# A change to a kernel

A Trainium2 kernel in raw Bass. Each change is traced through the code before it is run; then its result is given, and at the end why.

## The inputs

The reference program's inputs, by name, type and shape:

~~~text
x: float32 [6250, 128]
src: int32 [100000]
dst: int32 [100000]
edge_attr_128: float32 [100000, 128]
edge_type_8: int32 [100000]
L0_gnn_W: float32 [128, 128]
L0_gnn_b: float32 [128]
L0_gnn_We: float32 [128, 128]
L0_gnn_be: float32 [128]
L1_gnn_q_w: float32 [128, 128]
L1_gnn_q_b: float32 [128]
L1_gnn_k_w: float32 [128, 128]
L1_gnn_v_w: float32 [128, 128]
L1_gnn_out_w: float32 [128, 128]
L1_gnn_out_b: float32 [128]
L1_gnn_g1: float32 [128]
L1_gnn_b1: float32 [128]
L1_gnn_lin1_w: float32 [512, 128]
L1_gnn_lin1_b: float32 [512]
L1_gnn_lin2_w: float32 [128, 512]
L1_gnn_lin2_b: float32 [128]
L1_gnn_g2: float32 [128]
L1_gnn_b2: float32 [128]
L2_gnn_W1: float32 [8, 128, 256]
L2_gnn_root1: float32 [128, 256]
L2_gnn_b1: float32 [256]
L2_gnn_W2: float32 [8, 256, 128]
L2_gnn_root2: float32 [256, 128]
L2_gnn_b2: float32 [128]
L3_gnn_Wq: float32 [128, 128]
L3_gnn_bq: float32 [128]
L3_gnn_Wk: float32 [128, 128]
L3_gnn_bk: float32 [128]
L3_gnn_Wv: float32 [128, 128]
L3_gnn_bv: float32 [128]
L3_gnn_Wskip: float32 [128, 128]
L3_gnn_bskip: float32 [128]
L3_gnn_Wgate: float32 [256, 128]
L3_gnn_Wfuse: float32 [128, 128]
~~~

## The kernel

This version passes the check below. Parts that the changes do not touch are left out, as marked.

~~~python
from contextlib import ExitStack
import concourse.bass as bass
from concourse import mybir
P = 128
D = 128
N = 6250
E = 100000
NW = 50
NP = NW * P
REST = N - (N // P) * P
LASTW = N // P
T = 832
TB = 7
TA = TB * P
EP, EC = 125, E // 125
RELS = 8
# ... lines 17 to 19 left out
HID = 256
# ... lines 21 to 29 left out
X = mybir.AxisListType.X
class Chain:
    def __init__(self, eng, sem):
        self.eng, self.sem, self.n = eng, sem, 0
    def step(self, ins):
        ins.then_inc(self.sem, 1)
        self.n = self.n + 1
        self.eng.wait_ge(self.sem, self.n)
# ... lines 38 to 50 left out
def windows_of(nc, g, engine, first, count=4, at=TA, top=NW - 1):
    _, values = nc.values_load_multi_w_load_instructions(
        g.rows[0:1, bass.ds(first + at, count)], engines=(engine,), min_val=0, max_val=top,
        skip_runtime_bounds_check_because="tile_tables clamps every entry to this range")
    return values
# ... lines 56 to 64 left out
class Stage:
# ... lines 66 to 71 left out
    def sb(self, name, shape, dt=F32):
        return self.ctx.enter_context(self.nc.sbuf_tensor(f"{self.name}_{name}", shape, dt))
    def ps(self, name, shape=(P, 512), dt=F32):
        return self.ctx.enter_context(self.nc.psum_tensor(f"{self.name}_{name}", list(shape), dt))
def survey(nc, g, sem, a):
# ... lines 77 to 79 left out
    with Stage(nc, "sv") as st:
# ... lines 81 to 84 left out
        digit, junk = st.sb("digit", [EP, EC], BF16), st.sb("junk", [EP, EC], BF16)
        below, edge = st.sb("below", [EP, NW + 1]), st.sb("edge", [EP, NW])
        junks = st.sb("junks", [EP, 2, EC], BF16)
        first = st.sb("first", [P, NW + 1])
        cnti = st.sb("cnti", [P, NW], I32)
        ntile, begin, end, base, tmp, final, size = (
            st.sb(k, [P, NW]) for k in ("ntile", "begin", "end", "base", "tmp", "final", "size"))
        pairs, ahead = st.sb("pairs", [NW, NW]), st.sb("ahead", [NW, NW])
        mine, sums, wide = st.sb("mine", [NW, 1]), st.sb("sums", [NW, 2]), st.sb("wide", [NW, 2, NW])
        each, past = st.sb("each", [P, TB, NW]), st.sb("past", [P, TB, NW])
        spare, order = st.sb("spare", [P, NW]), st.sb("order", [P, 1])
# ... lines 96 to 103 left out
        dv, fell, flagged, counted, counts_in, totalled = (
# ... lines 105 to 107 left out
        with nc.Block() as block:
# ... lines 109 to 159 left out
            def _(dve):
                c = Chain(dve, dv)
                nc.vector.memset(g.x[:, LASTW * D:], 0.0).then_inc(x_rest, 1)
# ... lines 163 to 192 left out
                nc.vector.tensor_reduce(falls[:, :], fall[:, :], X, ALU.add).then_inc(fell, 1)
# ... lines 194 to 212 left out
                c.step(nc.vector.tensor_tensor(pairs[:, :], ahead[:, :], ntile[0:NW, :], ALU.mult))
                nc.vector.tensor_reduce(sums[:, 0:1], pairs[:, :], X, ALU.add)
                c.step(nc.vector.tensor_reduce(sums[:, 1:2], ahead[:, :], X, ALU.add))
                nc.vector.tensor_scalar(wide[:, 0, :], g.ident[0:NW, 0:NW], sums[:, 0:1], None, ALU.mult)
                nc.vector.tensor_scalar(wide[:, 1, :], g.ident[0:NW, 0:NW], sums[:, 1:2], None, ALU.mult).then_inc(ranked, 1)
                dve.wait_ge(spread_out, 1)
                nc.vector.tensor_copy(begin[:, :], ps[:, 128:128 + NW])
                c.step(nc.vector.tensor_copy(tmp[:, :], ps[:, 128 + NW:128 + 2 * NW]))
# ... lines 221 to 226 stand in the diff
                                                      ALU.mult, ALU.add))
                c.step(nc.vector.tensor_scalar(tmp[:, :], g.iota[:, 0:NW], float(NW - 1), None, ALU.subtract))
                tiles = g.tile_f[:, :].unsqueeze(2).broadcast_to([P, TB, NW])
                c.step(nc.vector.tensor_tensor(each[:, :, :], begin[:, :].unsqueeze(1).broadcast_to([P, TB, NW]), tiles,
# ... lines 231 to 252 left out
def tables(nc, g, sem, a, early, scratch):
    W = 16
    GR = EC // W
    B8 = TB + 1
    K = NW // 5
# ... lines 258 to 264 left out
    with Stage(nc, "tb") as st:
# ... lines 266 to 271 left out
        less, var, rstd, shift = (st.sb(k, [P, NW]) for k in ("less", "var", "rstd", "shift"))
        nsrc, rstd2, shift2 = (st.sb(k, [P, NW]) for k in ("nsrc", "rstd2", "shift2"))
        junk = scratch[:, 0:4 * D].rearrange("p (b f) -> p b f", b=4)
        hn = scratch[:, 4 * D:24 * D].rearrange("p (b w f) -> p b w f", b=4, w=5)
        ps = st.ps("ps")
        pt = [st.ps("pt0"), st.ps("pt1")]
        (dv, built, counted, squared, evened, rooted, scaled, normed, asked, answered, scaled2, sent_a, sent_d,
         laid, turned, taken, keyed, kept, out) = (
            sem("tb_" + k) for k in ("dv", "built", "counted", "squared", "evened", "rooted", "scaled", "normed",
# ... lines 281 to 289 left out
        with nc.Block() as block:
            @block.sync
            def _(sp):
# ... lines 293 to 299 left out
                sp.dma_start(g.rows[:, :], g.rows_d).then_inc(out, 16)
                sp.wait_ge(out, 64)
                sp.wait_ge(keyed, 1)
                for b in range(TB):
                    n = min(P, T - b * P)
                    sp.dma_start(view(g.keys_d.tensor, P + b * P * P, [[P, n], [1, P]]), keys[0:n, b, :]).then_inc(kept, 16)
                    sp.dma_start(view(g.local_d.tensor, b * P * P, [[P, n], [1, P]]), local[0:n, b, :]).then_inc(kept, 16)
                sp.dma_start(view(g.keys_d.tensor, 0, [[P, 1], [1, P]]), pads[:, :]).then_inc(kept, 16)
# ... lines 308 to 332 left out
            def _(act):
# ... lines 334 to 342 left out
                for v in range(NW):
                    nc.scalar.activation(g.h[:, v * D:(v + 1) * D], g.x[:, v * D:(v + 1) * D], ACT.Relu,
                                         bias=shift[:, v:v + 1], scale=rstd[:, v:v + 1]).then_inc(normed, 1)
# ... lines 346 to 359 left out
                for k in BY_ACT:
                    if turn_of[k]:
                        act.wait_ge(hn_out[slot[k]], 16 * turn_of[k])
                    for v in range(5 * k, 5 * k + 5):
                        nc.scalar.activation(hn[:, slot[k], v % 5, :], g.x[:, v * D:(v + 1) * D], ACT.Relu,
                                             bias=shift2[:, v:v + 1], scale=rstd2[:, v:v + 1]).then_inc(sent_a, 1)
# ... lines 366 to 383 left out
            def _(dve):
# ... lines 385 to 393 left out
                for i in range(GR):
                    if i >= 2:
                        dve.wait_ge(counted, i - 1)
                    cols = slice(i * W, (i + 1) * W)
# ... lines 398 to 404 left out
                    if i == LAY:
                        dve.wait_ge(got[1], 16 * B8)
                        dl, keep = rawf[:, :, 1, :], ok[:, :, :]
# ... lines 408 to 471 left out
def sort_edges(nc, g, sem, src, dst, etype, attr):
    LO, HI = P, NW
    S = 4
    with Stage(nc, "so") as st:
# ... lines 476 to 480 left out
        count, total, base = (st.sb(k, [EP, P]) for k in ("count", "total", "base"))
        before = st.sb("before", [EP, EP])
# ... lines 483 to 487 left out
        sent = [[sem(f"so_sent{k}{s}") for s in range(S)] for k in range(2)]
        fetched = [sem(f"so_fetched{s}") for s in range(S)]
        kept = [sem(f"so_kept{s}") for s in range(S)]
        with nc.Block() as block:
# ... lines 492 to 512 left out
            def _(dve):
                with dve.If(dve.value_load(g.unsorted[0:1, 0:1], min_val=0, max_val=E) > 0):
# ... lines 515 to 521 left out
                    for turn in range(2):
# ... lines 523 to 532 left out
                        first = c.n
# ... lines 534 to 545 left out
                        first = c.n
# ... lines 547 to 569 left out
            def _(pool):
                with pool.If(pool.value_load(g.unsorted[0:1, 0:1], min_val=0, max_val=E) > 0):
                    nc.gpsimd.iota(pay[:, :, 3:4], [[1, EC], [0, 1]], base=0, channel_multiplier=EC).then_inc(staged, 1)
                    def stage(i, s):
                        nc.gpsimd.tensor_copy(idx_s[:, s:s + 1], posi[:, bass.ds(i * S + s, 1)]).then_inc(staged, 1)
                    for turn in range(2):
                        pool.wait_ge(numbered, turn + 1)
                        with pool.Fori(0, EC // S) as i:
                            for s in range(S):
                                stage(i, s)
                                nc.gpsimd.tensor_copy(pay_s[:, s, :], pay[:, bass.ds(i * S + s, 1), :]
                                                      .rearrange("p one k -> p (one k)")).then_inc(staged, 1)
                            pool.wait_ge(staged, 2 * turn * EC + 2 * S * (i + 1) + 1)
                            pool.nop(nofuse=True)
                            for s in range(S):
                                pool.indirect_dma_start(g.pass_d[turn],
                                                        bass.IndirectOffsetOnAxis(idx_s[:, s:s + 1], 0),
                                                        pay_s[:, s, :], None).then_inc(sent[turn][s], 16)
                            for s in range(S):
                                pool.wait_ge(sent[turn][s], 16 * (i + 1))
# ... lines 590 to 592 left out
                    with pool.Fori(0, EC // S) as i:
# ... lines 594 to 597 left out
                        for s in range(S):
                            pool.indirect_dma_start(frow[:, s, :], None, attr,
                                                    bass.IndirectOffsetOnAxis(idx_s[:, s:s + 1], 0)).then_inc(fetched[s], 16)
                        for s in range(S):
# ... lines 602 to 620 stand in the diff
    def x_of(self, v):
# ... lines 622 to 627 stand in the diff
            if self.biases[k] is not None:
                sp.dma_start(self.bias[:, k * D:(k + 1) * D], self.biases[k].partition_broadcast(P)).then_inc(self.ld, 16)
    def prepare(self, dve):
        nc = self.nc
        c = Chain(dve, self.dv)
        nc.vector.memset(self.eps[:, :], EPS)
        for k in range(3):
            if self.biases[k] is None:
                nc.vector.memset(self.bias[:, k * D:(k + 1) * D], 0.0)
        dve.wait_ge(self.ld, 16 * self.loads)
# ... lines 638 to 658 stand in the diff
        act.nop(nofuse=True)
        nc.scalar.activation(self.junk[:, :], self.x_of(v), ACT.Identity,
                             accum_out=self.total[:, :]).then_inc(self.squared, 1)
        act.wait_ge(self.squared, 3 * k + 1)
# ... lines 663 to 665 left out
        nc.scalar.activation(self.junk[:, :], self.x_of(v), ACT.Square, bias=self.less[:, :],
                             accum_out=self.var[:, :]).then_inc(self.squared, 1)
        act.wait_ge(self.squared, 3 * k + 3)
        nc.scalar.activation(self.rstd[:, :], self.var[:, :], ACT.Sqrt, bias=self.eps[:, :],
                             scale=1.0 / D).then_inc(self.rooted, 1)
    def scales(self, dve, k):
        nc = self.nc
        dve.wait_ge(self.rooted, k + 1)
# ... lines 674 to 699 stand in the diff
        if not first:
            pe.wait_ge(self.biased, k)
            pe.wait_ge(self.queried, k)
        self.nc.tensor.matmul(self.po[:, 0:3 * D], self.ht[:, :], self.w[:, :], start=True, stop=True) \
            .then_inc(self.projected, 1)
    def add_bias(self, dve, k, first=False):
        v = self.window(mybir.EngineType.DVE, k)
        dve.wait_ge(self.projected, k + 1)
        self.nc.vector.tensor_tensor(self.query_of(v), self.po[:, 2 * D:3 * D], self.bias[:, 2 * D:],
                                     ALU.add).then_inc(self.queried, 1)
        if not first:
            dve.wait_ge(self.stored, 16 * k)
        self.nc.vector.tensor_tensor(self.vk[:, :], self.po[:, 0:2 * D], self.bias[:, 0:2 * D],
                                     ALU.add).then_inc(self.biased, 1)
def gather_nodes(nc, g, sem, name, table, index, coef, weights, biases, scale, queries):
    R = 32
# ... lines 716 to 718 left out
    with Stage(nc, name) as st:
        rows = st.sb("rows", [P, R, D])
        sel = st.sb("sel", [P, V, G, P])
        ps = [st.ps(f"ps{b}") for b in range(B)]
        nodes = Nodes(nc, g, sem, st, name, weights, biases, False, scale, queries)
        gathered = [sem(f"{name}_g{r}") for r in range(R // G)]
        sel_made, summed, added = sem(name + "_sel"), sem(name + "_summed"), sem(name + "_added")
        with nc.Block() as block:
            @block.gpsimd
            def _(pool):
                for t in range(MOST):
                    n = t // G
                    if t >= R and t % G == 0:
                        pool.wait_ge(summed, t - R + G)
                    pool.indirect_dma_start(rows[:, t % R, :], None, table, bass.IndirectOffsetOnAxis(index[:, t:t + 1], 0)) \
                        .then_inc(gathered[n % (R // G)], 16)
            @block.sync
# ... lines 736 to 743 stand in the diff
                nodes.land(sp)
            @block.scalar
            def _(act):
                act.wait_ge(nodes.ready, 1)
# ... lines 748 to 754 stand in the diff
                pe.wait_ge(nodes.ready, 1)
                for t in range(T):
                    n, i, r = t // G, t // S, t % S
                    if t % G == 0:
# ... lines 759 to 773 left out
            def _(dve):
# ... lines 775 to 792 left out
                nodes.prepare(dve)
                make_sel(0)
                make_sel(1)
                for n in range(T // G):
                    i, q = n // (S // G), n % (S // G)
                    if n + 2 < T // G:
                        make_sel(n + 2)
                    for s in range(G):
                        add(n * G + s)
# ... lines 802 to 808 stand in the diff
                    nodes.scales(dve, k)
                    nodes.join(dve, k)
                    nodes.add_bias(dve, k)
def gather_first(nc, g, sem, a, queries, own):
    R = 16
    G = 4
    B = 4
    H = 8
# ... lines 817 to 820 left out
    DVE_, ACT_, SP_ = mybir.EngineType.DVE, mybir.EngineType.Activation, mybir.EngineType.SP
    with Stage(nc, "l0e") as st:
        rows = st.sb("rows", [P, R, 2 * D])
# ... lines 824 to 829 left out
        deg, both, part, more, has = (st.sb("deg", [P, 1]), st.sb("both", [P, 2]), st.sb("part", [P, 2]), st.sb("more", [P, 1]),
# ... lines 831 to 835 left out
        rstd, shift = st.sb("rstd", [P, 1]), st.sb("shift", [P, 1])
        junk, hc, ht = st.sb("junk", [P, D]), st.sb("hc", [P, D]), st.sb("ht", [P, D])
        vk, prod = st.sb("vk", [P, 2 * D]), st.sb("prod", [P, D])
# ... lines 839 to 851 left out
        def reach(eng, one, value):
            if not isinstance(value, int) or value > 0:
                eng.wait_ge(one, value)
        def cols(v, n=D):
            return bass.ds(v * n, n)
        with nc.Block() as block:
# ... lines 858 to 865 left out
            def _(sp):
                def keep_x(k):
                    if here(k):
                        v = window_of(nc, g, SP_, k)
                        sp.wait_ge(x_done, k + 1)
                        sp.dma_start(g.stash_d[:, cols(v)], g.x[:, cols(v)]).then_inc(x_kept, 16)
                def keep_turned(k):
                    if here(k):
                        v = window_of(nc, g, SP_, k)
                        sp.wait_ge(moved, k + 1)
                        sp.dma_start(g.stash_d[:, bass.ds(v * D + NP, D)], ht[:, :]).then_inc(ht_kept, 16)
                def store(k):
                    if here(k):
                        v = window_of(nc, g, SP_, k)
                        sp.wait_ge(halved, k + 1)
                        sp.dma_start(g.pair_d[bass.ds(v * P, P), :], vk[:, :]).then_inc(stored, 16)
                def steps(features):
                    def rows_of(i):
                        first = windows_of(nc, g, SP_, R * i, R, 0, E - P)
                        for r in range(R):
                            e0 = first[r]
                            reach(sp, summed, R * (i - 1) + r + 1)
                            sp.dma_start(rows[:, r, D:2 * D], features[bass.ds(e0, P), :]).then_inc(loaded[r], 16)
# ... lines 889 to 915 left out
            def _(act):
# ... lines 917 to 951 left out
                def norm(k):
                    v = window_of(nc, g, ACT_, k)
                    act.wait_ge(scaled, 2 * k + 2)
                    reach(act, turned, k)
                    act.nop(nofuse=True)
                    nc.scalar.activation(hc[:, :], g.x[:, cols(v)], ACT.Relu, bias=shift[:, :],
                                         scale=rstd[:, :]).then_inc(normed, 1)
# ... lines 959 to 1053 left out
            def _(dve):
                c = Chain(dve, dv)
                def add(t, s, w):
                    dve.wait_ge(summed, t + 1)
                    reach(dve, added, t)
                    one = acc[:, bass.ds(w * W0, W0)]
# ... lines 1060 to 1074 left out
                def count(k, v):
# ... lines 1076 to 1106 left out
                def leave(k, v):
# ... lines 1108 to 1111 left out
                    nc.vector.tensor_copy(vk[:, :], pv[:, 0:2 * D]).then_inc(halved, 1)
                    dve.wait_ge(queried, k + 1)
                    dve.wait_ge(halved, k + 1)
                    nc.vector.tensor_tensor(prod[:, :], q, vk[:, D:], ALU.mult).then_inc(multiplied, 1)
                    dve.wait_ge(multiplied, k + 1)
                    nc.vector.tensor_reduce(own[:, cols(v, H)], prod[:, :].rearrange("p (h d) -> p h d", h=H),
                                            X, ALU.add).then_inc(scored, 1)
# ... lines 1119 to 1166 left out
def after_first(nc, g, sem):
    W0 = 2 * D + RELS
    acc3 = g.acc0[:, :].rearrange("p (w f) -> p w f", f=W0)
    with Stage(nc, "l0b") as st:
        pc = st.ps("pc")
        dv, restored, lined = (sem("l0b_" + k) for k in ("dv", "restored", "lined"))
        with nc.Block() as block:
# ... lines 1174 to 1178 left out
            def _(dve):
# ... lines 1180 to 1184 left out
                c.step(nc.vector.tensor_copy(g.rel[:, late], g.late[:, 1, :]))
                nc.vector.tensor_copy(g.count[:, :].rearrange("p (w f) -> p w f", f=RELS), acc3[:, :, 2 * D:])
                nc.vector.scalar_tensor_tensor(g.msg_i[:, :], g.src_i[:, :], float(RELS), g.rel[:, :], ALU.mult, ALU.add)
                dve.wait_ge(lined, 1)
                nc.vector.tensor_scalar(g.lead[:, :], pc[:, 0:NS], g.tile_f[:, 0:1], None, ALU.is_equal)
                nc.vector.tensor_scalar(g.rest[:, :], pc[:, 0:NS], g.tile_f[:, 0:1], None, ALU.not_equal)
class Outputs:
# ... lines 1192 to 1202 stand in the diff
        self.po = st.ps("o_po")
        (self.ld, self.halved, self.clamped, self.capped, self.shared, self.evened, self.turned, self.moved, self.mixed,
         self.biased, self.gated, self.acted, self.apart, self.weighed, self.done, self.sent) = (
            sem(f"l3o_{k}") for k in ("ld", "halved", "clamped", "capped", "shared", "evened", "turned", "moved", "mixed",
                                      "biased", "gated", "acted", "apart", "weighed", "done", "sent"))
# ... lines 1208 to 1215 stand in the diff
        sp.dma_start(self.wg[:, :], a["L3_gnn_Wgate"][0:P, :]).then_inc(sent, 16)
# ... lines 1217 to 1228 stand in the diff
        if k < NW:
            v = windows_of(self.nc, self.g, mybir.EngineType.SP, k + P // 2, count=1, at=2 * TA, top=LASTW - 1)[0]
            sp.wait_ge(self.done, k + 1)
            sp.dma_start(self.out[bass.ds(v * P, P), :], self.res[:, k % 2, :]).then_inc(self.sent, 16)
            return
        if k == NW:
            sp.wait_ge(self.sent, 16 * NW)
        v = LASTW - 1 + k - NW
        rows = min(P, N - v * P)
        sp.wait_ge(self.done, k + 1)
        sp.dma_start(self.out[v * P:v * P + rows, :], self.res[0:rows, k % 2, :]).then_inc(self.sent, 16)
    def land(self, sp):
        sp.wait_ge(self.sent, 16 * self.EACH)
    def share(self, act, k):
        nc = self.nc
        v = self.window(mybir.EngineType.Activation, k)
        act.wait_ge(self.shared, k + 1)
        if k >= 1:
            act.wait_ge(self.mixed, k)
        for h in range(self.H):
            at = h * (D // self.H)
            act.nop(nofuse=True)
            ins = nc.scalar.activation(self.z[:, at:at + D // self.H], self.acc[:, self.part(v, at, D // self.H)],
# ... lines 1252 to 1255 left out
    def move(self, act, k):
        act.wait_ge(self.turned, k + 1)
        if k >= 1:
            act.wait_ge(self.gated, k)
        self.nc.scalar.copy(self.ht[:, :], self.po[:, 0:D]).then_inc(self.moved, 1)
    def shift(self, act, k):
        act.wait_ge(self.mixed, k + 1)
        self.nc.scalar.activation(self.xt[:, :], self.po[:, 0:D], ACT.Identity, bias=self.bs[:, 0:1]).then_inc(self.biased, 1)
    def squash(self, act, k):
        act.wait_ge(self.gated, k + 1)
        if k >= 1:
            act.wait_ge(self.weighed, k)
# ... lines 1268 to 1277 stand in the diff
        self.nc.tensor.matmul(self.po[:, 0:D], self.wskip[:, :], self.ht[:, :], start=True, stop=False)
        self.nc.tensor.matmul(self.po[:, 0:D], self.z[:, :], self.g.ident[:, :], start=False, stop=True).then_inc(self.mixed, 1)
    def gate(self, pe, k):
        pe.wait_ge(self.biased, k + 1)
        self.nc.tensor.matmul(self.po[:, 0:2 * D], self.xt[:, :], self.wf[:, :, :].rearrange("p k f -> p (k f)"),
                              start=True, stop=False)
        self.nc.tensor.matmul(self.po[:, 0:D], self.ht[:, :], self.wg[:, :], start=False, stop=True).then_inc(self.gated, 1)
    def prepare(self, dve):
        nc, g = self.nc, self.g
        at = 2 * TA
# ... lines 1288 to 1292 left out
    def cap(self, dve, k):
        v = self.window(mybir.EngineType.DVE, k)
        if k >= 1:
            dve.wait_ge(self.evened, k)
        self.nc.vector.tensor_scalar(self.den[:, :], self.acc[:, self.part(v, D, self.H)], 0.5, None,
                                     ALU.max).then_inc(self.capped, 1)
    def invert(self, dve, k):
        dve.wait_ge(self.capped, k + 1)
# ... lines 1301 to 1307 stand in the diff
        if k >= 1:
            dve.wait_ge(self.done, k)
        self.nc.vector.scalar_tensor_tensor(self.diff[:, 1, :], self.gates[:, 0, :], 1.0, self.diff[:, 0, :],
# ... lines 1311 to 1320 stand in the diff
    G = 4
    GS = S // G
    R = 48
    RG = R // G
    V = 4
    own = 2 * heads if first else heads
    late = outputs is not None
    LAG = 7
    TB3 = 512 // aw
    NB = 2 if late else 3
    with Stage(nc, name) as st:
        o = outputs(st) if late else None
        rows = g.xh[:, 0:R * 2 * D].rearrange("p (r f) -> p r f", f=2 * D)
# ... lines 1334 to 1342 left out
        both = st.sb("both", [P, 2 * P])
# ... lines 1344 to 1348 left out
        join = st.sb("join", [P, 2, P])
# ... lines 1350 to 1375 left out
        with nc.Block() as block:
# ... lines 1377 to 1385 left out
            def _(sp):
# ... lines 1387 to 1390 left out
                for s in range(NS):
# ... lines 1392 to 1396 left out
                    if s >= 2:
                        sp.wait_ge(fell, s - 1)
                        if first:
                            sp.wait_ge(firsts, s - 1)
                    sp.dma_start(mask[:, b, :, :].rearrange("p k e -> p (k e)"), g.mask_d[s * P:(s + 1) * P, :]) \
                        .then_inc(mask_in[b], 16)
                    sp.dma_start(ends[:, b, :, :], view(g.ends_d.tensor, s * S, [[0, HS], [TA, 2], [1, S]])) \
# ... lines 1404 to 1415 stand in the diff
                held = {}
                def look_up(n):
                    if n % GS == 0:
                        held["ws"] = windows_of(nc, g, mybir.EngineType.PE, n * G, S)
# ... lines 1420 to 1427 left out
                def turn_scores(b):
# ... lines 1429 to 1431 left out
                    nc.tensor.transpose(pb[:, 0:P], scores[:, b % 2, :], g.ident[:, :]).then_inc(scores_turned, 1)
# ... lines 1433 to 1590 left out
            def _(dve):
# ... lines 1592 to 1672 left out
                def shift(b):
# ... lines 1674 to 1822 left out
def layer1(nc, g, sem, a, queries, own):
    H = 8
    AW = D + 2 * H
    K = FF // P
# ... lines 1827 to 1849 left out
                norm = sd.sb("norm", [P, 2, 8])
# ... lines 1851 to 1867 left out
                def cols(k):
                    lo, hi = of_group(k)
                    return slice(lo * D, hi * D), (hi - lo) * D
# ... lines 1871 to 2098 left out
def gather_relations(nc, g, sem, name, table, index, width, acc, a):
    R = 16
    G = 4
    B = 5
    LAG = 3
    K3 = 3 * RELS
    with Stage(nc, name) as st:
        rows = st.sb("rows", [P, R, width])
# ... lines 2107 to 2114 left out
        pt, pm = st.ps("pt"), st.ps("pm")
        pr = pt[:, HID:HID + D]
        px = pt[:, HID + D:HID + 2 * D]
        w, root, bias = st.sb("w", [P, 2, RELS, D]), st.sb("root", [P, 2, D]), st.sb("bias", [P, D])
        hc, ht = st.sb("hc", [P, HID]), st.sb("ht", [P, 2, HID])
# ... lines 2120 to 2124 left out
        dv, split, selt_made, counted, marked, weighed, coef_made, sel_made, summed, added = (
            sem(f"{name}_{k}") for k in ("dv", "split", "selt", "counted", "marked", "weighed", "coef", "sel", "summed",
                                         "added"))
        ld, picked, turned, moved, rooted, mult, taken, biased, rtaken, own_out, own_turned, own_moved = (
            sem(f"{name}_{k}") for k in ("ld", "picked", "turned", "moved", "rooted", "mult", "taken", "biased", "rtaken",
                                         "own_out", "own_turned", "own_moved"))
        stored = [sem(f"{name}_stored{b}") for b in range(2)]
        with nc.Block() as block:
# ... lines 2133 to 2167 left out
            def _(act):
                for k in range(NW):
# ... lines 2170 to 2182 left out
                    for j in range(2):
                        nc.scalar.activation(ht[:, k % 2, j * P:(j + 1) * P], pt[:, j * P:(j + 1) * P], ACT.Relu,
                                             bias=b_own[:, j:j + 1]).then_inc(moved, 1)
# ... lines 2186 to 2191 left out
            def _(pe):
                def count(s, k0, k1):
# ... lines 2194 to 2348 left out
def layer2(nc, g, sem, a):
    with Stage(nc, "l2") as st:
        acc = st.sb("acc", [P, NW * HID])
        with Stage(nc, "l2a") as s1:
            W = 5
            K = NW // W
            x3 = g.x[:, :].rearrange("p (w f) -> p w f", f=D)
            w = s1.sb("w", [P, RELS, HID])
            ht = s1.sb("ht", [P, 2, D])
            msg = s1.sb("msg", [P, 2, RELS * HID])
            total, less = s1.sb("total", [P, NW]), s1.sb("less", [P, NW])
            var, rstd, shift = s1.sb("var", [P, NW]), s1.sb("rstd", [P, NW]), s1.sb("shift", [P, NW])
            junk = s1.sb("junk", [P, W, D])
            pt = [s1.ps("pt0"), s1.ps("pt1")]
# ... lines 2363 to 2366 left out
            stored = [sem(f"l2a_stored{b}") for b in range(2)]
            with nc.Block() as block:
# ... lines 2369 to 2381 left out
                def _(act):
# ... lines 2383 to 2392 left out
                    def norm(v):
                        act.wait_ge(scaled, v // W + 1)
                        nc.scalar.activation(g.h[:, v * D:(v + 1) * D], g.x[:, v * D:(v + 1) * D], ACT.Relu,
                                             bias=shift[:, v:v + 1], scale=rstd[:, v:v + 1]).then_inc(normed, 1)
# ... lines 2397 to 2424 left out
                def _(pe):
# ... lines 2426 to 2432 left out
                    for v in range(NW):
                        if v + 1 < NW:
                            turn(v + 1)
                        pe.wait_ge(moved, v + 1)
# ... lines 2437 to 2442 left out
                def _(dve):
# ... lines 2444 to 2452 left out
                    def scales(k):
# ... lines 2454 to 2456 left out
                        nc.vector.tensor_tensor(shift[:, ks], less[:, ks], rstd[:, ks], ALU.mult).then_inc(scaled, 1)
# ... lines 2458 to 2462 left out
                    for v in range(NW):
# ... lines 2464 to 2466 left out
                        if v >= 2:
                            dve.wait_ge(stored[v % 2], 16 * (v // 2))
# ... lines 2469 to 2477 left out
def layer3(nc, g, sem, a, out):
    H = 2
    AW = D + H
    with Stage(nc, "l3") as st:
        acc = st.sb("acc", [P, NW * AW])
        with Stage(nc, "l3t") as tables:
            queries = tables.sb("queries", [P, NP])
            gather_nodes(nc, g, sem, "l2f", g.msg2_d.rearrange("n (r f) -> (n r) f", r=RELS), g.msg_i, g.coef,
# ... lines 2486 to 2492 left out
def gnn_stack(nc, a, out):
    with ExitStack() as ctx:
        sem = Semaphores(nc)
        def sb(name, shape, dt=F32):
            return ctx.enter_context(nc.sbuf_tensor(name, shape, dt))
        g = Held()
        g.iota_i, g.tile_i = sb("iota_i", [P, P], I32), sb("tile_i", [P, TB], I32)
        g.iota, g.tile_f = sb("iota", [P, P]), sb("tile_f", [P, TB])
        g.ident, g.ones = sb("ident", [P, P]), sb("ones", [P, P])
# ... lines 2502 to 2504 left out
        g.dloc, g.rel, g.coef = sb("dloc", [P, TA]), sb("rel", [P, TA]), sb("coef", [P, TA])
        g.edges_d = nc.dram_tensor("edges_d", (3, E + P), I32, kind="Internal").ap()
        g.unsorted = sb("unsorted", [1, 1], I32)
        g.pass_d = [nc.dram_tensor(f"pass{k}_d", (E, 4), I32, kind="Internal").ap() for k in range(2)]
        g.attr_d = nc.dram_tensor("attr_d", (E, D), F32, kind="Internal").ap()
        g.rows = sb("rows", [1, 2 * TA + P], I32)
        g.deg = sb("deg", [P, NW])
        g.count = sb("count", [P, NW * RELS])
        g.rows_d = nc.dram_tensor("rows_d", (1, 2 * TA + P), I32, kind="Internal").ap()
        g.keys_d = nc.dram_tensor("keys_d", (P + T * P + P,), F32, kind="Internal").ap()
# ... lines 2515 to 2520 stand in the diff
        g.identb = sb("identb", [P, P], BF16)
        g.lead, g.rest = sb("lead", [P, NS]), sb("rest", [P, NS])
        g.by_head, g.of_head, g.by_tile = sb("by_head", [P, HS]), sb("of_head", [HS, P]), sb("by_tile", [P, S])
# ... lines 2524 to 2527 left out
        g.msg1_d = nc.dram_tensor("msg1_d", (NP, RELS * HID), F32, kind="Internal").ap()
# ... lines 2529 to 2534 left out
        first = middle.enter_context(Stage(nc, "l1t"))
# ... lines 2536 to 2569 left out
~~~

## The check

Each version is built for the chip and then run in the instruction-level simulator with its race detector on. The run must end, and the outputs must be finite and agree with the reference within bounds. A version can fail by a data race, a semaphore race, a deadlock, NaN or inf, wrong values, a read of memory that it has not written, or a refusal by the build. The simulator fills memory that was never written with NaN and refuses most reads of bytes that still belong to an earlier tile. The race detector takes semaphore waits and drains, with what follows from them, as order. Queue order serves between TensorE's matmuls and transposes, except in the row-tile case below; on another engine it does not order a compute instruction's write after an earlier compute instruction's read, whatever the distance. It also counts as data races, when nothing orders them, two engines on one PSUM bank and 32-partition quadrant, reads included; two matmuls from different row tiles of one tiling mode into one bank and quadrant; and two Pool instructions in which different Q7 cores both read or both write the same 16 partitions, the cores being counted from each operand's start partition. A wait on an engine's compute instruction covers its earlier compute instructions. Most reads of SBUF or PSUM bytes last written under another tensor's name are refused, padding included.

## Change 1, to the kernel above

~~~diff
--- before.py
+++ after.py
@@ -221,6 +221,11 @@
                 c.step(nc.vector.scalar_tensor_tensor(spare[:, :], tmp[:, :], g.tile_f[:, 0:1], g.iota[:, 0:NW],
                                                       ALU.is_equal, ALU.mult))
                 c.step(nc.vector.tensor_reduce(order[:, :], spare[:, :], X, ALU.add))
+                for k in range(2):
+                    nc.vector.tensor_scalar(spare[:, k:k + 1], g.tile_f[:, 0:1], float(NW + k),
+                                            tmp[:, LASTW - 1 + k:LASTW + k], ALU.is_equal, ALU.mult)
+                c.step(nc.vector.tensor_copy(spare[:, 2:3], order[:, :]))
+                c.step(nc.vector.tensor_reduce(order[:, :], spare[:, 0:3], X, ALU.add))
                 c.step(nc.vector.tensor_copy(g.orderi[:, :], order[:, :]))
                 c.step(nc.vector.tensor_tensor(end[:, :], begin[:, :], ntile[:, :], ALU.add))
                 c.step(nc.vector.scalar_tensor_tensor(base[:, :], begin[:, :], -128.0, first[:, 0:NW],
@@ -602,19 +607,20 @@
                             pool.wait_ge(kept[s], 16 * (i + 1))
                             pool.nop(nofuse=True)
 class Nodes:
+    EACH = 5
     def __init__(self, nc, g, sem, st, name, weights, biases, transposed, scale, queries):
         self.nc, self.g, self.queries, self.scale = nc, g, queries, scale
         self.weights, self.biases, self.transposed = weights, biases, transposed
         self.w, self.bias = st.sb("w", [P, 3 * D]), st.sb("bias", [P, 3 * D])
         self.total, self.less, self.var = st.sb("total", [P, 1]), st.sb("less", [P, 1]), st.sb("var", [P, 1])
         self.rstd, self.shift, self.eps = st.sb("rstd", [P, 1]), st.sb("shift", [P, 1]), st.sb("eps", [P, 1])
-        self.junk, self.hc, self.ht = st.sb("junk", [P, D]), st.sb("hc", [P, D]), st.sb("ht", [P, D])
-        self.vk, self.both = st.sb("vk", [P, 2 * D]), st.sb("both", [P, D])
+        self.junk, self.ht, self.vk = st.sb("junk", [P, D]), st.sb("ht", [P, D]), st.sb("vk", [P, 2 * D])
+        self.pairs = st.sb("pairs", [P, 2, self.EACH, 2, D])
         self.pt, self.po = st.ps("pt"), st.ps("po")
         (self.ld, self.ready, self.squared, self.rooted, self.scaled, self.normed, self.turned, self.moved, self.projected,
-         self.biased, self.queried, self.stored, self.h_kept, self.x_kept, self.joined, self.dv) = (
+         self.biased, self.queried, self.stored, self.kept, self.joined, self.dv) = (
             sem(f"{name}_{k}") for k in ("ld", "ready", "squared", "rooted", "scaled", "normed", "turned", "moved",
-                                         "projected", "biased", "queried", "stored", "h_kept", "x_kept", "joined", "ndv"))
+                                         "projected", "biased", "queried", "stored", "kept", "joined", "ndv"))
         self.loads = 3 + sum(b is not None for b in biases)
     def window(self, engine, k):
         return window_of(self.nc, self.g, engine, k)
@@ -622,6 +628,10 @@
         return self.g.x[:, bass.ds(v * D, D)]
     def query_of(self, v):
         return self.queries[:, bass.ds(v * D, D)]
+    def both_of(self, k):
+        return self.pairs[:, k // self.EACH % 2, k % self.EACH, 0, :]
+    def h_of(self, k):
+        return self.pairs[:, k // self.EACH % 2, k % self.EACH, 1, :]
     def load(self, sp):
         for k in range(3):
             sp.dma_start(self.w[:, k * D:(k + 1) * D], self.weights[k]).then_inc(self.ld, 16)
@@ -638,21 +648,18 @@
         c.step(nc.vector.tensor_scalar(self.w[:, 2 * D:], self.w[:, 2 * D:], self.scale, None, ALU.mult))
         nc.vector.tensor_scalar(self.bias[:, 2 * D:], self.bias[:, 2 * D:], self.scale, None,
                                 ALU.mult).then_inc(self.ready, 1)
-    def keep_x(self, sp, k):
-        v = self.window(mybir.EngineType.SP, k)
+    def keep(self, sp, k):
+        first = k - self.EACH + 1
         sp.wait_ge(self.joined, k + 1)
-        sp.dma_start(self.g.stash_d[:, bass.ds(v * D, D)], self.both[:, :]).then_inc(self.x_kept, 16)
-    def keep_h(self, sp, k):
-        v = self.window(mybir.EngineType.SP, k)
-        sp.wait_ge(self.normed, k + 1)
-        sp.dma_start(self.g.stash_d[:, bass.ds(v * D + NP, D)], self.hc[:, :]).then_inc(self.h_kept, 16)
+        sp.dma_start(self.g.late_d[:, first * 2 * D:(k + 1) * 2 * D],
+                     self.pairs[:, k // self.EACH % 2, :, :, :].rearrange("p w k f -> p (w k f)")).then_inc(self.kept, 16)
     def store(self, sp, k):
         v = self.window(mybir.EngineType.SP, k)
         sp.wait_ge(self.biased, k + 1)
         sp.dma_start(self.g.pair_d[bass.ds(v * P, P), :], self.vk[:, :]).then_inc(self.stored, 16)
     def land(self, sp):
-        for one in (self.x_kept, self.h_kept, self.stored):
-            sp.wait_ge(one, 16 * NW)
+        sp.wait_ge(self.kept, 16 * (NW // self.EACH))
+        sp.wait_ge(self.stored, 16 * NW)
     def stats(self, act, k):
         nc = self.nc
         v = self.window(mybir.EngineType.Activation, k)
@@ -674,26 +681,29 @@
         nc.vector.reciprocal(self.rstd[:, :], self.rstd[:, :]).then_inc(self.scaled, 1)
         dve.wait_ge(self.scaled, 2 * k + 1)
         nc.vector.tensor_tensor(self.shift[:, :], self.less[:, :], self.rstd[:, :], ALU.mult).then_inc(self.scaled, 1)
-    def join(self, dve, k, first=False):
+    def join(self, dve, k):
         v = self.window(mybir.EngineType.DVE, k)
         dve.wait_ge(self.normed, k + 1)
-        if not first:
-            dve.wait_ge(self.x_kept, 16 * k)
-        self.nc.vector.tensor_tensor(self.both[:, :], self.x_of(v), self.hc[:, :], ALU.add).then_inc(self.joined, 1)
-    def norm(self, act, k, first=False):
+        if k >= 2 * self.EACH:
+            dve.wait_ge(self.kept, 16 * (k // self.EACH - 1))
+        self.nc.vector.tensor_tensor(self.both_of(k), self.x_of(v), self.h_of(k), ALU.add).then_inc(self.joined, 1)
+    def norm(self, act, k):
         v = self.window(mybir.EngineType.Activation, k)
         act.wait_ge(self.scaled, 2 * k + 2)
-        if not first:
-            act.wait_ge(self.h_kept, 16 * k)
-            act.wait_ge(self.joined, k)
+        if k >= 2 * self.EACH:
+            act.wait_ge(self.kept, 16 * (k // self.EACH - 1))
         act.nop(nofuse=True)
-        self.nc.scalar.activation(self.hc[:, :], self.x_of(v), ACT.Relu, bias=self.shift[:, :],
+        self.nc.scalar.activation(self.h_of(k), self.x_of(v), ACT.Relu, bias=self.shift[:, :],
                                   scale=self.rstd[:, :]).then_inc(self.normed, 1)
     def turn(self, pe, k):
         pe.wait_ge(self.normed, k + 1)
-        self.nc.tensor.transpose(self.pt[:, 0:D], self.hc[:, :], self.g.ident[:, :]).then_inc(self.turned, 1)
+        if k >= 1:
+            pe.wait_ge(self.moved, k)
+        self.nc.tensor.transpose(self.pt[:, 0:D], self.h_of(k), self.g.ident[:, :]).then_inc(self.turned, 1)
     def move(self, act, k):
         act.wait_ge(self.turned, k + 1)
+        if k >= 1:
+            act.wait_ge(self.projected, k)
         self.nc.scalar.copy(self.ht[:, :], self.pt[:, 0:D]).then_inc(self.moved, 1)
     def project(self, pe, k, first=False):
         pe.wait_ge(self.moved, k + 1)
@@ -736,8 +746,8 @@
             def _(sp):
                 nodes.load(sp)
                 for k in range(NW):
-                    nodes.keep_h(sp, k)
-                    nodes.keep_x(sp, k)
+                    if k % nodes.EACH == nodes.EACH - 1:
+                        nodes.keep(sp, k)
                     if k >= 1:
                         nodes.store(sp, k - 1)
                 nodes.store(sp, NW - 1)
@@ -748,7 +758,7 @@
                 for k in range(NW):
                     act.wait_ge(added, min(S * (k + 3) + 12, T))
                     nodes.stats(act, k)
-                    nodes.norm(act, k, first=k == 0)
+                    nodes.norm(act, k)
                     nodes.move(act, k)
             @block.tensor
             def _(pe):
@@ -802,7 +812,7 @@
                     if q == 1 and i >= 4:
                         nodes.scales(dve, i - 4)
                     if q == 2 and i >= 4:
-                        nodes.join(dve, i - 4, first=i == 4)
+                        nodes.join(dve, i - 4)
                     if q == 3 and i >= 4:
                         nodes.add_bias(dve, i - 4, first=i == 4)
                 for k in range(NS - 4, NW):
@@ -1192,11 +1202,13 @@
     H = 2
     AW = D + H
     EACH = NW + 2
+    FEW = 3
+    LOADS = -(-NW // FEW) + 1
     def __init__(self, nc, g, sem, st, a, out, acc):
         self.nc, self.g, self.a, self.out, self.acc = nc, g, a, out, acc
         self.wskip, self.wg, self.wf = st.sb("wskip", [P, D]), st.sb("wg", [P, D]), st.sb("wf", [P, 2, D])
         self.bs, self.den = st.sb("bs", [P, 1]), st.sb("den", [P, self.H])
-        self.both, self.h = st.sb("o_both", [P, 2, D]), st.sb("o_h", [P, 2, D])
+        self.pairs = [t[:, 0:self.FEW * 2 * D].rearrange("p (w k f) -> p w k f", k=2, f=D) for t in (g.coef, g.rel)]
         self.z, self.ht, self.xt = st.sb("o_z", [P, D]), st.sb("o_ht", [P, D]), st.sb("o_xt", [P, D])
         self.gates, self.diff = st.sb("o_gates", [P, 2, D]), st.sb("o_diff", [P, 2, D])
         self.res = st.sb("o_res", [P, 2, D])
@@ -1208,8 +1220,6 @@
         self.landed = [sem(f"l3o_landed{b}") for b in range(2)]
     def window(self, engine, k):
         return window_of(self.nc, self.g, engine, k) if k < NW else LASTW - 1 + k - NW
-    def cols(self, v, at=0):
-        return bass.ds(v * D + at, D) if not isinstance(v, int) else slice(v * D + at, v * D + at + D)
     def load(self, sp):
         a, sent = self.a, self.ld
         sp.dma_start(self.wskip[:, :], a["L3_gnn_Wskip"]).then_inc(sent, 16)
@@ -1217,12 +1227,34 @@
         sp.dma_start(self.wf[:, 0, :], a["L3_gnn_Wgate"][P:2 * P, :]).then_inc(sent, 16)
         sp.dma_start(self.wf[:, 1, :], a["L3_gnn_Wfuse"]).then_inc(sent, 16)
         sp.dma_start(self.bs[:, :], a["L3_gnn_bskip"].rearrange("(p o) -> p o", o=1)).then_inc(sent, 16)
-    def fetch(self, sp, k):
-        v = self.window(mybir.EngineType.SP, k)
-        if k >= 2:
-            sp.wait_ge(self.done, k - 1)
-        sp.dma_start(self.h[:, k % 2, :], self.g.stash_d[:, self.cols(v, NP)]).then_inc(self.landed[k % 2], 16)
-        sp.dma_start(self.both[:, k % 2, :], self.g.stash_d[:, self.cols(v)]).then_inc(self.landed[k % 2], 16)
+    def place(self, k):
+        return (k // self.FEW, k % self.FEW) if k < NW else (self.LOADS - 1, k - NW)
+    def both_of(self, k):
+        j, i = self.place(k)
+        return self.pairs[j % 2][:, i, 0, :]
+    def h_of(self, k):
+        j, i = self.place(k)
+        return self.pairs[j % 2][:, i, 1, :]
+    def wait_landed(self, eng, k):
+        j = self.place(k)[0]
+        eng.wait_ge(self.landed[j % 2], 16 * (j // 2 + 1 + (j == self.LOADS - 1)))
+    def fetch(self, sp, j):
+        if j >= 2:
+            sp.wait_ge(self.done, self.FEW * (j - 1))
+        if j < self.LOADS - 1:
+            first, n = j * self.FEW, min(self.FEW, NW - j * self.FEW)
+            sp.dma_start(self.pairs[j % 2][:, 0:n, :, :].rearrange("p w k f -> p (w k f)"),
+                         self.g.late_d[:, first * 2 * D:(first + n) * 2 * D]).then_inc(self.landed[j % 2], 16)
+            return
+        for i in range(2):
+            at = self.window_rank(sp, i)
+            sp.dma_start(self.pairs[j % 2][:, i, :, :].rearrange("p k f -> p (k f)"),
+                         self.g.late_d[:, bass.ds(at * 2 * D, 2 * D)]).then_inc(self.landed[j % 2], 16)
+    def window_rank(self, sp, i):
+        return windows_of(self.nc, self.g, mybir.EngineType.SP, NW + i, count=1, at=2 * TA)[0]
+    def fetch_after(self, sp, k):
+        if (k + 1) % self.FEW == 0 and (k + 1) // self.FEW + 1 < self.LOADS:
+            self.fetch(sp, (k + 1) // self.FEW + 1)
     def store(self, sp, k):
         if k == 0:
             sp.wait_ge(self.clamped, 1)
@@ -1268,10 +1300,10 @@
         self.nc.scalar.activation(self.gates[:, :, :].rearrange("p k f -> p (k f)"), self.po[:, 0:2 * D],
                                   ACT.Tanh).then_inc(self.acted, 1)
     def turn(self, pe, k):
-        pe.wait_ge(self.landed[k % 2], 32 * (k // 2 + 1))
+        self.wait_landed(pe, k)
         if k >= 1:
             pe.wait_ge(self.acted, k)
-        self.nc.tensor.transpose(self.po[:, 0:D], self.h[:, k % 2, :], self.g.ident[:, :]).then_inc(self.turned, 1)
+        self.nc.tensor.transpose(self.po[:, 0:D], self.h_of(k), self.g.ident[:, :]).then_inc(self.turned, 1)
     def mix(self, pe, k):
         pe.wait_ge(self.moved, k + 1)
         pe.wait_ge(self.evened, k + 1)
@@ -1301,7 +1333,7 @@
         self.nc.vector.reciprocal(self.den[:, :], self.den[:, :]).then_inc(self.shared, 1)
     def take_apart(self, dve, k):
         dve.wait_ge(self.acted, k + 1)
-        self.nc.vector.tensor_tensor(self.diff[:, 0, :], self.gates[:, 1, :], self.h[:, k % 2, :],
+        self.nc.vector.tensor_tensor(self.diff[:, 0, :], self.gates[:, 1, :], self.h_of(k),
                                      ALU.subtract).then_inc(self.apart, 1)
     def weigh(self, dve, k):
         dve.wait_ge(self.apart, k + 1)
@@ -1311,10 +1343,10 @@
                                             ALU.add, ALU.mult).then_inc(self.weighed, 1)
     def finish(self, dve, k):
         dve.wait_ge(self.weighed, k + 1)
-        dve.wait_ge(self.landed[k % 2], 32 * (k // 2 + 1))
+        self.wait_landed(dve, k)
         if k >= 2:
             dve.wait_ge(self.sent, 16 * (k - 1))
-        self.nc.vector.scalar_tensor_tensor(self.res[:, k % 2, :], self.diff[:, 1, :], 0.5, self.both[:, k % 2, :],
+        self.nc.vector.scalar_tensor_tensor(self.res[:, k % 2, :], self.diff[:, 1, :], 0.5, self.both_of(k),
                                             ALU.mult, ALU.add).then_inc(self.done, 1)
 def attention_edges(nc, g, sem, name, heads, queries, first, acc, aw, outputs=None):
     HD = D // heads
@@ -1404,12 +1436,11 @@
                         .then_inc(mask_in[b], 16)
                     if late and s >= LAG + 2:
                         o.store(sp, s - LAG - 2)
-                        o.fetch(sp, s - LAG)
+                        o.fetch_after(sp, s - LAG - 2)
                 if late:
                     for k in range(NS - LAG - 2, o.EACH):
                         o.store(sp, k)
-                        if k + 2 < o.EACH:
-                            o.fetch(sp, k + 2)
+                        o.fetch_after(sp, k)
                     o.land(sp)
             @block.tensor
             def _(pe):
@@ -2515,6 +2546,7 @@
         g.node_d = nc.dram_tensor("node_d", (NP, D), F32, kind="Internal").ap()
         g.pair_d = nc.dram_tensor("pair_d", (NP, 2 * D), F32, kind="Internal").ap()
         g.stash_d = nc.dram_tensor("stash_d", (P, 2 * NP), F32, kind="Internal").ap()
+        g.late_d = nc.dram_tensor("late_d", (P, NW * 2 * D), F32, kind="Internal").ap()
         g.local_d = nc.dram_tensor("local_d", (T * P,), BF16, kind="Internal").ap()
         g.mask_d = nc.dram_tensor("mask_d", (T * HS, 4 * P), BF16, kind="Internal").ap()
         g.ends_d = nc.dram_tensor("ends_d", (2, TA), F32, kind="Internal").ap()
~~~

### Trace

1. Hunks, in order.
 - survey: two `tensor_scalar` into `spare[:, 0:2]`, a copy into `spare[:, 2:3]`, and a second reduce into `order`.
 - Nodes: `hc` and `both` become `pairs [P,2,5,2,128]`; `h_kept` and `x_kept` become `kept`.
 - keep/land: one DMA per five windows into `late_d`.
 - join/norm/turn/move: waits change.
 - gather_nodes: the call sites follow.
 - Outputs: `pairs` are views of `g.coef` and `g.rel`; loads come in groups of three, `LOADS` = 17 + 1 = 18.
 - turn/take_apart/finish: `h_of`, `both_of`, `wait_landed`.
 - attention_edges SP: `fetch_after`.
 - gnn_stack: `late_d (128, 12800)`.

2. survey values. `tmp` holds each window's rank on all partitions, and `order[p]` is the window of rank p, so it is 0 for p >= 50. LASTW = 48. For k=0 the new column is (p == 50) * rank of window 47; for k=1 it is (p == 51) * rank of window 48. The sum of three columns leaves `order[0:50]` alone and puts the two ranks at 50 and 51. The entries from 64 up stay 0.

3. survey order. Does the write of `spare[:, 0:1]` collide with the reduce that reads `spare`? That reduce is in `c.step`, which waits for it. The two `tensor_scalar` have no wait between them, but they write different columns and read only `tile_f` and `tmp`. The copy's `c.step` wait covers them, and the final reduce overwrites `order` after the copy that read it has finished. An fp32 immediate beside a `[P,1]` pointer scalar is an ordinary pair; the Trainium skill (VectorE page) describes a scalar operand as either kind, read per partition. All start at partition 0.

4. Nodes slots. k=0..4 use half 0, 5..9 half 1, 10..14 half 0. `keep` runs at k=4, 9, ..., 49, ten times, with columns `first*256` to `(k+1)*256`; at k=49 that is 11520:12800, the end of `late_d`. It waits `joined >= k+1`; `join` waits `normed`, so both parts of all five entries are written. `land` asks 16*10 = 160, which matches.

5. Reuse of a half. norm(10) and join(10) wait `kept >= 16*(2-1)` = 16, the store of group 0. norm(49) waits 16*8 = 128, groups 0..7, and group 7 used the same half as group 9. The PE transpose of `h_of(0)` is also an older reader: move(0) on ACT waited `turned >= 1` before norm(10). join(0) is covered because keep(4) waited for it.

6. Can `kept >= 16` be met by the wrong store? keep(9) is issued after `joined >= 10`, and nothing printed makes SP wait for keep(4) first, so both may be in flight on one semaphore. The DMA page warns that two DMAs sharing one semaphore can fill each other's count. On silicon this is a real weakness. Under the check the comparable printed case is `finish`: `dve.wait_ge(self.sent, 16 * (k - 1))` with store(k-1) able to be in flight beside store(k-2), both SP DMAs on one semaphore, and that version passes. This does not prove the new wait sound; it makes a report less likely. The suspicion stays open as the main risk.

7. Removed waits. norm lost `h_kept` and `joined`, which guarded the single `hc`; ten slots replace it. `rstd` and `shift`: scales(k+1) waits `rooted >= k+2`, produced by ACT after norm(k), and a wait covers earlier ACT work. stats(k+1) writes `rstd` after waiting `squared >= 3(k+1)+3`, which also covers norm(k). `less` is rewritten after ACT has waited `scaled >= 2k+2`.

8. `pt` and `ht`. turn(k) now waits `moved >= k`, closing the overwrite of `pt` against move(k-1). move(k) waits `projected >= k`, closing `ht` against project(k-1). Could that hang? ACT reaches move(k) after `scaled >= 2k+2`; DVE does scales(k) after add_bias(k-1), which waited `projected >= k`. The value is already there.

9. SP in gather_nodes: at k=4 keep(4) waits for join(4), and only then store(3) is issued. join(4) follows add_bias(3) on DVE, which needs `stored >= 48`, stores 0..2, issued by k=3. add_bias(4) needs store(3), which follows keep(4). No cycle.

10. Outputs groups. Group j holds k=3j..3j+2; group 16 holds 48 and 49 (n=2); group 17 holds k=50, 51. 3*256 = 768 columns fit in TA = 896. `landed[1]` gets groups 1, 3, ..., 15, eight times 16, then two DMAs of group 17: 160. `wait_landed` for j=17 gives 16*(8+1+1) = 160. For j=16 it is 16*9 = 144, from nine even groups. j=2 waits 32, equal to two loads.

11. Reuse: fetch(2) waits `done >= 3`, fetch(17) waits `done >= 48`, the end of group 15. `done` follows the transpose, `take_apart` and `finish` of those windows through `turned`, `acted`, `apart` and `weighed`. Thus two loads of different groups never share a `landed` semaphore in flight.

12. Issue points: `fetch_after` at k=2 gives j=2, at k=47 gives 17, at k=50 gives 18, refused by `< LOADS`. The two loops cover k=0..51 once. The load for k=6 is issued at s=11, where the old code issued it at s=13, so SP does not come later than before. The initial fetches are in lines left out; the old printed loop began at index 2, so two start before it, now groups 0 and 1.

13. Group 17 addresses: `window_rank` reads `rows[2*TA + 50 + i]`, ranks in 0..49, within `late_d`. These are the columns for windows 47 and 48, matching `window(50)` and `window(51)`. The order-to-rows copy is in left-out lines; `rows_d` has P = 128 tail entries and is loaded whole. `store(0)` waited `clamped`, and the clamped entries start at 64.

14. `g.coef` and `g.rel` keep their names, so no foreign-name read arises. The gather's use of `coef` is in an earlier block. Other users inside attention_edges are left out. Space: Nodes grows 10240 - 1024 = 9216 bytes per partition; Outputs shrinks by 2048. The total cannot be formed.

15. Weighing: counts, slots and ranks agree. The riskiest access is norm(10) overwriting `pairs` half 0 while keep(4) may still read it; `act.wait_ge(self.kept, 16 * (k // self.EACH - 1))` closes it, provided the shared count is accepted as `sent` is. Next come the unseen space total and unseen uses of `g.rel`. The version is expected to pass, with a semaphore race the likeliest failure.

Verdict before the run: it passes the check (chance of passing: 71 in 100).

### Result

The version failed with a semaphore race.

~~~text
SemaphoreRace: DVE (I-122937) waits for semaphore $115 l3o_sent >= 688, which can be met by SP (I-93559) (incremented it to 688) and also by SP (I-93570) (incremented it to 704): on hardware the wait may pass after either.
~~~

## Trying a fix

DVE's wait for `l3o_sent` >= 688 is that of `finish(44)`: 16 * (44 - 1) counts stores 0 to 42. SP's increment to 688 ends `store(42)`, and its increment to 704 ends `store(43)`. The latter is issued after `done` >= 44, which `finish(43)` supplies before `finish(44)` waits, and SP never waits for `store(42)`. The increments of both stores can therefore mix. `store(43)` is the first one of the tail loop. There the change replaced the `fetch` after every store by `fetch_after`; the landings of those per-window fetches likely carried the missing order. A repair must order each store after the stores already counted, and SP, which issues them, can do so without a new semaphore. `kept` has the same form: `keep(9)` can precede the wait of `norm(10)` or `join(10)` for 16.

~~~diff
--- before.py
+++ after.py
@@ -651,4 +651,6 @@
     def keep(self, sp, k):
         first = k - self.EACH + 1
+        if first:
+            sp.wait_ge(self.kept, 16 * (k // self.EACH))
         sp.wait_ge(self.joined, k + 1)
         sp.dma_start(self.g.late_d[:, first * 2 * D:(k + 1) * 2 * D],
@@ -1259,4 +1261,6 @@
         if k == 0:
             sp.wait_ge(self.clamped, 1)
+        else:
+            sp.wait_ge(self.sent, 16 * k)
         if k < NW:
             v = windows_of(self.nc, self.g, mybir.EngineType.SP, k + P // 2, count=1, at=2 * TA, top=LASTW - 1)[0]
~~~

Before `store(k)` SP has seen all 16 * k earlier increments, so 704 is ordered after 688, the count `finish(44)` needs; `keep(9)` likewise follows the 16 of `keep(4)`. SP waits only for DMAs that it has already issued, so no cycle arises, and neither space nor semaphores grow. The remaining risk is a fault that this one hid, such as an unseen use of `g.rel` or `g.coef`, or another order that the dropped fetches carried. Chance of passing: 84 in 100.

The patched version passed the check.

The run confirms the patch as a pair; neither hunk ran alone, nor on a chip. It cures the fault with more order than needed: stores no longer overlap, and printed waits already order `kept`. "A repair must order each store" is too strong: ordering its increment after `finish`'s wait serves too. "SP never waits for `store(42)`" fails at `sp.wait_ge(self.sent, 16 * NW)`. That `store(43)` opens the tail rests on the value of `NS`, which no printed line gives.

## Why change 1 failed

An increment that a wait did not count is safe if ordered after that wait or after the increments it counted. Before the change neither was needed at this wait, because its count was already met. SP issued fetch(44) after store(42), and `finish(44)` first waited for `landed[0] >= 736`. By the Trainium skill's DMA page an increment lands after every earlier write of its SDMA engine. Now window 44 comes with group 14, fetched after store(38). Why no earlier `finish` was reported rests on left-out lines; inside the main loop the `local` loads issued after each store likely carried the same order. On a chip the increments of the two stores could mix, so `res` could be overwritten while store 42 still reads it. Not run.

The trace in hindsight. Step 6 quoted the failing wait, saw store(k-1) in flight beside store(k-2), and set it aside because the earlier version passes. It never asked what else ordered them there. The removed `o.fetch(sp, s - LAG)` and `o.fetch(sp, k + 2)`, with `dve.wait_ge(self.landed[k % 2], 32 * (k // 2 + 1))`, showed that each landing had followed store(k-2). Steps 10 to 12 recounted the new loads and never asked what the old ones ordered.

Steps 6 and 15 left `kept` open as the main risk, and the try followed them. Printed lines order it. join(9) follows add_bias(8) with `stored >= 128`, which includes store(7), issued by SP after keep(4). So keep(9), which waits for join(9), is issued with keep(4) complete, and step 6's claim that both may be in flight is false.

To carry over. When a change batches or removes DMAs, list the waits on their completion and ask which earlier transfers of the same queue those waits also covered. Then recheck every shared-semaphore wait with two DMAs in flight without that cover.
